# A change to a kernel

A Trainium2 kernel in Tile for eight cores. Each change is traced through the code before it is run; then its result is given, and at the end why.

## The inputs

From the reference program:

~~~python
kernel_name = 'mk_adaln_d1_jaxref_r8_7e01bd'
~~~

The reference program's inputs, by name, type and shape, before any split over the cores:

~~~text
L0_attn_x: bfloat16 [16, 256, 256]
L0_attn_w_qkv: bfloat16 [768, 256]
L0_attn_b_qkv: bfloat16 [768]
L0_attn_w_o: bfloat16 [256, 256]
L0_attn_b_o: bfloat16 [256]
L0_ffn_router_w: bfloat16 [8, 256]
L0_ffn_gate_w: bfloat16 [8, 512, 256]
L0_ffn_up_w: bfloat16 [8, 512, 256]
L0_ffn_down_w: bfloat16 [8, 256, 512]
L0_c: bfloat16 [16, 256]
L0_wmod: bfloat16 [256, 1536]
~~~

## The kernel

This version passes the check below.

~~~python
from concourse import mybir
from concourse.masks import make_identity, make_upper_triangular
BF = mybir.dt.bfloat16
F32 = mybir.dt.float32
I32 = mybir.dt.int32
EN = mybir.EngineType
ACT = mybir.ActivationFunctionType
ALU = mybir.AluOpType
X = mybir.AxisListType.X
P = 128
E = 8
EULER = 2.718281828459045
def input_shard_spec():
    rows = ("core_a", "core_b", "hbm")
    return {"L0_attn_x": (rows, None, None), "L0_c": (rows, None)}
def kernel(tc, ins, outs):
    nc = tc.nc
    V, S, G, T, SY = nc.vector, nc.scalar, nc.gpsimd, nc.tensor, nc.sync
    x, c = ins["L0_attn_x"], ins["L0_c"]
    wqkv, bqkv = ins["L0_attn_w_qkv"], ins["L0_attn_b_qkv"]
    wo, bo = ins["L0_attn_w_o"], ins["L0_attn_b_o"]
    rw, gw, uw, dw = (ins["L0_ffn_router_w"], ins["L0_ffn_gate_w"], ins["L0_ffn_up_w"], ins["L0_ffn_down_w"])
    wmod = ins["L0_wmod"]
    out = outs[0]
    with (
        tc.sbuf_pool(name="const", bufs=1) as cp,
        tc.sbuf_pool(name="work", bufs=2) as wp,
        tc.psum_pool(name="ps", bufs=2) as pp,
        tc.manual_schedule(engines={EN.PE, EN.Activation, EN.DVE, EN.Pool}),
    ):
        def ps(tag, dt=F32):
            return pp.tile([P, 512 if dt == F32 else 1024], dt, name=f"ps{tag}" + ("" if dt == F32 else "h"), tag=tag, bufs={"A": 4, "B": 2, "C": 2}[tag])
        x_sb = cp.tile([P, 4, 256], BF, name="x_sb")
        xv = x[:, :, :].rearrange("b (n p) d -> p (b n) d", p=P)
        SY.dma_start(out=x_sb[:, 0:2, :], in_=xv[:, 0:2, :])
        cT = cp.tile([P, 2, 2], BF, name="cT")
        S.dma_start(out=cT[:].rearrange("p b k -> p (b k)"), in_=c[:, :].rearrange("b (k p) -> p (b k)", p=P), allow_slow_non_contiguous=True)
        wm = [cp.tile([P, 2, 512], BF, name=f"wm{i}") for i in range(3)]
        wmv = wmod[:, :].rearrange("(k p) m -> p k m", p=P)
        S.dma_start(out=wm[0][:], in_=wmv[:, :, 0:512])
        SY.dma_start(out=x_sb[:, 2:4, :], in_=xv[:, 2:4, :])
        S.preload_act_table(ACT.Silu)
        wT = cp.tile([P, 2, 768], BF, name="wT")
        SY.dma_start_transpose(out=wT[:], in_=wqkv[:, :])
        rows = cp.tile([8, P], BF, name="rows")
        G.dma_start(out=rows[0:6, :], in_=bqkv[:].rearrange("(n p) -> n p", p=P))
        G.dma_start(out=rows[6:8, :], in_=bo[:].rearrange("(n p) -> n p", p=P))
        rw_n = cp.tile([8, 256], BF, name="rw_n")
        SY.dma_start(out=rw_n[:], in_=rw[:, :])
        wo_n = cp.tile([P, 2, 256], BF, name="wo_n")
        SY.dma_start(out=wo_n[:], in_=wo[:, :].rearrange("(k p) d -> p k d", p=P))
        for i in range(1, 3):
            S.dma_start(out=wm[i][:], in_=wmv[:, :, 512 * i : 512 * i + 512])
        gT, uT, dT = [], [], []
        for e in range(E):
            for lst, nm, src, shp in ((gT, "g", gw, [P, 2, 512]), (uT, "u", uw, [P, 2, 512]), (dT, "d", dw, [P, 4, 256])):
                t = cp.tile(shp, BF, name=f"{nm}T{e}")
                SY.dma_start_transpose(out=t[:], in_=src[e])
                lst.append(t)
        dz = cp.tile([P, 512], BF, name="dz")
        V.memset(dz[:], 0.0)
        def warm(dst, n):
            for _ in range(n):
                T.matmul(dst, lhsT=dz[:, 0:P], rhs=dz[:, 0 : dst.free_size()], start=True, stop=True, skip_group_check=True)
        pz = ps("B")
        warm(pz[:], 7)
        mhalf = cp.tile([P, 4], F32, name="mhalf")
        V.memset(mhalf[:], -0.5)
        ident = cp.tile([P, P], BF, name="ident")
        make_identity(nc, ident[:])
        upper = cp.tile([P, P], BF, name="upper")
        make_upper_triangular(nc, upper[:])
        io32 = cp.tile([P, P], I32, name="io32")
        G.iota(io32[:], [[1, P]], base=1, channel_multiplier=0)
        vp = [cp.tile([P, 2, 16, 17], BF, name=f"vp{b}") for b in range(2)]
        for b in range(2):
            V.memset(vp[b][:, :, :, 16:17], 1.0)
        onesq = cp.tile([P, P], BF, name="onesq")
        iota1 = cp.tile([P, P], BF, name="iota1")
        tri = cp.tile([P, 8, 8], F32, name="tri")
        half = cp.tile([P, 2], F32, name="half")
        iv = ident[:].rearrange("p (j n r) -> p n j r", n=2, r=16)
        V.memset(tri[:], 0.0)
        eul = cp.tile([P, 16], F32, name="eul")
        V.memset(eul[:], EULER)
        V.memset(onesq[:], 1.0)
        hm = cp.tile([P, 2, 4], F32, name="hm")
        for n in range(2):
            V.tensor_reduce(hm[:, n, :], iv[:, n], X, ALU.add)
        V.tensor_reduce(half[:], hm[:], X, ALU.add)
        for e in range(1, 8):
            V.memset(tri[:, e, 0:e], 1e-30)
        scf = cp.tile([P, 2, 2], F32, name="scf")
        sch = cp.tile([P, 2, 2], BF, name="sch")
        scl = cp.tile([P, 2, 2], BF, name="scl")
        S.activation(scf[:], cT[:], ACT.Silu)
        S.preload_act_table(ACT.Exp)
        parts = [(k, s) for k in range(2) for s in (sch, scl)]
        def mod_part(i):
            pm = ps("A")
            for m in range(4):
                for n, (k, sc) in enumerate(parts):
                    T.matmul(pm[:, 2 * m : 2 * m + 2], lhsT=wm[i][:, k, 128 * m : 128 * m + 128], rhs=sc[:, :, k], start=n == 0, stop=n == 3)
            md = cp.tile([P, 2, 2, 2], F32, name=f"mod{i}")
            V.tensor_copy(md[:], pm[:, 0:8].rearrange("p (w k b) -> p w k b", w=2, k=2))
            return md[:, 0], md[:, 1]
        c1 = cp.tile([P, 2, 2], F32, name="c1")
        gab = cp.tile([P, 2, 2, 2], F32, name="gab")
        gaa = cp.tile([P, 2, 2, 2], F32, name="gaa")
        gas = cp.tile([P, 2, 2, 2], F32, name="gas")
        ga = gab[:, 0]
        bcol = cp.tile([P, 3, 2, 2], F32, name="bcol")
        bhl = cp.tile([P, 2, 3, 2, 2], BF, name="bhl")
        bc = cp.tile([P, 3, 2, 256], F32, name="bc")
        def mod_rest(mod1, mod2):
            (ga_r, sb), (cb, gb_r) = mod1, mod2
            for i, src in enumerate((ga_r, gb_r)):
                V.scalar_tensor_tensor(gaa[:, i], src, -1.0, src, ALU.mult, ALU.max)
                V.tensor_scalar(gas[:, i], src, 0.0, 2.0, ALU.is_ge, ALU.mult)
            V.tensor_scalar(gaa[:], gaa[:], 0.25, None, ALU.max)
            V.scalar_tensor_tensor(gab[:], gas[:], -1.0, gaa[:], ALU.add, ALU.mult)
            V.tensor_scalar(bcol[:, 0], cb, 1.0, None, ALU.add)
            V.tensor_copy(bcol[:, 1], sb)
            V.tensor_copy(bcol[:, 2], gab[:, 1])
            V.tensor_copy(bhl[:, 0], bcol[:])
            V.tensor_tensor(bhl[:, 1], bcol[:], bhl[:, 0], ALU.subtract)
        def mod_row(n, evac):
            pg = ps("C")
            for b in range(2):
                for k in range(2):
                    o = 256 * b + 128 * k
                    for hl in range(2):
                        T.matmul(pg[:, o : o + 128], lhsT=bhl[:, hl, n, k, b : b + 1].to_broadcast([P, P]), rhs=ident[:], start=hl == 0, stop=hl == 1)
            evac(bc[:, n], pg[:].rearrange("p (b d) -> p b d", b=2))
        cols = cp.tile([P, 8], BF, name="cols")
        kb = cp.tile([P, 2], F32, name="kb")
        qb = cp.tile([P, 2], F32, name="qb")
        qbm = cp.tile([P, 2, 2], F32, name="qbm")
        bog = cp.tile([P, 2, 2], BF, name="bog")
        rT = cp.tile([P, 2, 8], BF, name="rT")
        woT = [cp.tile([P, 2, 256], BF, name=f"woT{b}") for b in range(2)]
        def bias_columns():
            pt = ps("C", BF)
            T.transpose(pt[:, 0:8], rows[:], ident[0:8, 0:8])
            V.tensor_copy(cols[:], pt[:, 0:8])
            V.tensor_copy(qb[:], cols[:, 0:2])
            V.tensor_copy(kb[:], cols[:, 2:4])
            V.tensor_tensor(qbm[:], qb[:].unsqueeze(1).to_broadcast([P, 2, 2]), half[:].unsqueeze(2).to_broadcast([P, 2, 2]), ALU.mult)
        def out_weights_a(b):
            wog = wp.tile([P, 2, 256], BF, name="wog")
            for k in range(2):
                G.tensor_scalar(wog[:, k, :], wo_n[:, k, :], ga[:, k, b : b + 1], None, ALU.mult)
            pt = ps("C", BF)
            for t in range(2):
                for k in range(2):
                    T.transpose(pt[:, 256 * t + 128 * k : 256 * t + 128 * k + 128], wog[:, k, 128 * t : 128 * t + 128], ident[:])
            V.tensor_copy(woT[b][:], pt[:, 0:512].rearrange("p (t e) -> p t e", t=2))
        def out_weights_b():
            pb = ps("C")
            for b in range(2):
                for m in range(2):
                    for k in range(2):
                        T.matmul(pb[:, 2 * m + b : 2 * m + b + 1], lhsT=woT[b][:, k, 128 * m : 128 * m + 128], rhs=cols[:, 4 + k : 5 + k], start=k == 0, stop=k == 1)
            bg = wp.tile([P, 2, 2], F32, name="bg")
            V.tensor_tensor(bg[:], ga, cols[:, 6:8].unsqueeze(2).to_broadcast([P, 2, 2]), ALU.mult)
            V.tensor_tensor(bog[:], bg[:], pb[:, 0:4].rearrange("p (m b) -> p m b", m=2), ALU.add)
            pr = ps("C", BF)
            for k in range(2):
                T.transpose(pr[:, 8 * k : 8 * k + 8], rw_n[:, 128 * k : 128 * k + 128], ident[0:8, 0:8])
            V.tensor_copy(rT[:], pr[:, 0:16].rearrange("p (k e) -> p k e", k=2))
        def rstd(mv, n, nm):
            rs = wp.tile([P, n], F32, name=f"rs{nm}")
            V.tensor_scalar(rs[:], mv[:, :, 1], 1e-5, None, ALU.add)
            G.tensor_tensor(rs[:], rs[:], mhalf[:, 0:n], ALU.pow)
            return rs
        hT = cp.tile([P, 2, 2, 256], BF, name="hT")
        mv1 = cp.tile([P, 4, 2], F32, name="mv1")
        hn1 = [cp.tile([P, 2, 256], BF, name=f"hn1{b}") for b in range(2)]
        rs1 = cp.tile([P, 4], F32, name="rs1")
        def norm1_a():
            st = wp.tile([P, 4, 6], F32, name="st1")
            for n in range(4):
                V.bn_stats(st[:, n, :], x_sb[:, n, :])
            for n in range(4):
                V.bn_aggr(mv1[:, n, :], st[:, n, :])
            V.tensor_scalar(rs1[:], mv1[:, :, 1], 1e-5, None, ALU.add)
            G.tensor_tensor(rs1[:], rs1[:], mhalf[:], ALU.pow)
            V.tensor_copy(sch[:], scf[:])
            V.tensor_tensor(scl[:], scf[:], sch[:], ALU.subtract)
        def norm1_b():
            nb = wp.tile([P, 1], F32, name="nb")
            V.scalar_tensor_tensor(nb[:], mv1[:, 3, 0:1], -1.0, rs1[:, 3:4], ALU.mult, ALU.mult)
            for n in range(3):
                V.tensor_scalar(hn1[n // 2][:, n % 2, :], x_sb[:, n, :], mv1[:, n, 0:1], rs1[:, n : n + 1], ALU.subtract, ALU.mult)
            S.activation(hn1[1][:, 1, :], x_sb[:, 3, :], ACT.Identity, bias=nb[:], scale=rs1[:, 3:4])
        def modulate1(b):
            pt = ps("C", BF)
            for k in range(2):
                for i in range(2):
                    T.transpose(pt[:, 256 * k + 128 * i : 256 * k + 128 * i + 128], hn1[b][:, i, 128 * k : 128 * k + 128], ident[:])
            for k in range(2):
                src = pt[:, 256 * k : 256 * k + 256]
                if b == 0:
                    S.activation(hT[:, k, b, :], src, ACT.Identity, bias=sa[:, k, b : b + 1], scale=c1[:, k, b : b + 1])
                else:
                    V.tensor_scalar(hT[:, k, b, :], src, c1[:, k, b : b + 1], sa[:, k, b : b + 1], ALU.mult, ALU.add)
        qT = cp.tile([P, 2, 2, 2, 256], BF, name="qT")
        kT = cp.tile([P, 2, 2, 256], BF, name="kT")
        def proj_qk(t):
            pq, pk = ps("CB"[t]), ps("CB"[t])
            for k in range(2):
                for w, p_ in enumerate((pq, pk)):
                    T.matmul(p_[:], lhsT=wT[:, k, 256 * w + 128 * t : 256 * w + 128 * t + 128], rhs=hT[:, k, :, :], start=k == 0, stop=k == 1)
            pqv, pkv = (p_[:].rearrange("p (b q) -> p b q", b=2) for p_ in (pq, pk))
            V.tensor_scalar(qT[:, 0, t], pqv, qb[:, t : t + 1], half[:, 0:1], ALU.add, ALU.mult)
            if t == 0:
                S.activation(kT[:, t], pkv, ACT.Identity, bias=kb[:, t : t + 1])
            else:
                V.tensor_scalar(kT[:, t], pkv, kb[:, t : t + 1], None, ALU.add)
            if t == 0:
                S.activation(qT[:, 1, t], pqv, ACT.Identity, bias=qbm[:, 1, t : t + 1], scale=half[:, 1:2])
            else:
                V.tensor_scalar(qT[:, 1, t], pqv, qb[:, t : t + 1], half[:, 1:2], ALU.add, ALU.mult)
        pvs = []
        def proj_v(b):
            pv = ps("C")
            for i in range(2):
                for k in range(2):
                    T.matmul(pv[:, 256 * i : 256 * i + 256], lhsT=hT[:, k, b, 128 * i : 128 * i + 128], rhs=wT[:, k, 512:768], start=k == 0, stop=k == 1)
            pvs.append(pv)
        def proj_v_evac():
            for b in range(2):
                V.tensor_copy(vp[b][:, :, :, 0:16], pvs[b][:].rearrange("p (i h r) -> p i h r", i=2, r=16))
        class Group:
            pass
        order = [8 * t + 4 * jj + 2 * j + n for t in range(2) for jj in range(2) for n in range(2) for j in range(2)]
        def scores(G_):
            G_.p = {}
            for o in range(0, 16, 2):
                heads = order[o : o + 2]
                scs = [ps("A") for h in heads]
                for b in range(2):
                    for kt in range(2):
                        for h, sc in zip(heads, scs):
                            t, j, n = h // 8, h % 8 // 2, h % 2
                            r = slice(32 * j, 32 * j + 32)
                            T.matmul(sc[:, 256 * b + 128 * kt : 256 * b + 128 * kt + 128], lhsT=kT[r, t, b, 128 * kt : 128 * kt + 128], rhs=qT[r, n, t, b, 128 * G_.g : 128 * G_.g + 128], start=True, stop=True)
                for h, sc in zip(heads, scs):
                    G_.p[h] = wp.tile([P, 2, 2, P], BF, name="pT", tag=f"pT{h}", bufs=1)
                    S.activation(G_.p[h][:], sc[:].rearrange("p (b k q) -> p b k q", b=2, k=2), ACT.Exp, scale=0.25)
                yield
        def weigh(G_):
            G_.po = [ps("B") for b in range(2)]
            yield
            for o in range(0, 16, 2):
                for h in order[o : o + 2]:
                    for b in range(2):
                        for kt in range(2):
                            T.matmul(G_.po[b][:, 17 * h : 17 * h + 17], lhsT=G_.p[h][:, b, kt, :], rhs=vp[b][:, kt, h, :], start=kt == 0, stop=kt == 1, skip_group_check=True)
                yield
        def chain(G_, slow=False):
            g = G_.g
            ahead = slow or g == 0
            sfx = f"{g}" + ("s" if slow else "")
            evac = V.tensor_copy if ahead else S.copy
            def inputs(tag):
                po = ps(tag)
                for i in range(2):
                    T.matmul(po[:, 256 * i : 256 * i + 256], lhsT=ident[:], rhs=x_sb[:, 2 * i + g, :], start=i == 0, stop=False, skip_group_check=True)
                for i in range(2):
                    for k in range(2):
                        o = 256 * i + 128 * k
                        T.matmul(po[:, o : o + 128], lhsT=bog[:, k, i : i + 1].to_broadcast([P, P]), rhs=ident[:], start=False, stop=False, skip_group_check=True)
                return po
            if ahead:
                po = inputs("C")
            yield
            on = wp.tile([P, 2, 16, 16], BF, name="on")
            G_.rc = cp.tile([P, 2, 16], F32, name=f"rc{sfx}")
            for b in range(2):
                pov = G_.po[b][:, 0:272].rearrange("p (h r) -> p h r", r=17)
                V.reciprocal(G_.rc[:, b, :], pov[:, :, 16])
                V.tensor_tensor(on[:, b], pov[:, :, 0:16], G_.rc[:, b, :].unsqueeze(2).to_broadcast([P, 16, 16]), ALU.mult)
            yield
            if not ahead:
                po = inputs("B")
            pt = ps("C", BF)
            for i in range(2):
                for k in range(2):
                    T.transpose(pt[:, 256 * k + 128 * i : 256 * k + 128 * i + 128], on[:, i, 8 * k : 8 * k + 8, :], ident[:])
            oT = wp.tile([P, 2, 256], BF, name="oT")
            evac(oT[:], pt[:, 0:512].rearrange("p (k q) -> p k q", k=2))
            yield
            for i in range(2):
                for k in range(2):
                    T.matmul(po[:, 256 * i : 256 * i + 256], lhsT=oT[:, k, 128 * i : 128 * i + 128], rhs=woT[i][:, k, :], start=False, stop=k == 1, skip_group_check=True)
            x1 = po[:].rearrange("p (i d) -> p i d", i=2)
            yield
            st = wp.tile([P, 2, 6], F32, name="st")
            mv = wp.tile([P, 2, 2], F32, name="mv")
            for i in range(2):
                V.bn_stats(st[:, i, :], x1[:, i, :])
            for i in range(2):
                V.bn_aggr(mv[:, i, :], st[:, i, :])
            rs = rstd(mv, 2, "f")
            G_.x1 = cp.tile([P, 2, 256], F32, name=f"x1{sfx}")
            S.copy(G_.x1[:], x1)
            hc = wp.tile([P, 2, 256], F32, name="hc")
            h2 = cp.tile([P, 2, 256], BF, name=f"h2{sfx}")
            for i in range(2):
                V.scalar_tensor_tensor(hc[:, i, :], x1[:, i, :], mv[:, i, 0:1], c1b[:, i, :], ALU.subtract, ALU.mult)
            yield
            for i in range(2):
                V.scalar_tensor_tensor(h2[:, i, :], hc[:, i, :], rs[:, i : i + 1], sbb[:, i, :], ALU.mult, ALU.add)
            yield
            pt = ps("C", BF)
            for i in range(2):
                for k in range(2):
                    T.transpose(pt[:, 256 * k + 128 * i : 256 * k + 128 * i + 128], h2[:, i, 128 * k : 128 * k + 128], ident[:])
            G_.h2T = h2T = wp.tile([P, 2, 256], BF, name="h2T")
            evac(h2T[:], pt[:, 0:512].rearrange("p (k q) -> p k q", k=2))
            yield
            pl = ps("C")
            for i in range(2):
                for k in range(2):
                    T.matmul(pl[:, 8 * i : 8 * i + 8], lhsT=h2T[:, k, 128 * i : 128 * i + 128], rhs=rT[:, k, :], start=k == 0, stop=k == 1)
            lg = pl[:, 0:16].rearrange("p (i e) -> p i e", i=2)
            yield
            mx = wp.tile([P, 2], F32, name="mx")
            pe = wp.tile([P, 2, 8], F32, name="pe")
            z = wp.tile([P, 2], F32, name="z")
            z9 = wp.tile([P, 2], F32, name="z9")
            q = wp.tile([P, 2, 8, 8], F32, name="cmpq")
            sx = wp.tile([P, 2, 8], F32, name="sx")
            mask = cp.tile([P, 2, 8], BF, name=f"mask{sfx}")
            w = cp.tile([P, 2, 8], F32, name=f"w{sfx}")
            V.tensor_reduce(mx[:], lg, X, ALU.max)
            V.tensor_tensor(pe[:], lg, mx[:].unsqueeze(2).to_broadcast([P, 2, 8]), ALU.subtract)
            G_.pe, G_.z, G_.mask, G_.w = pe, z, mask, w
            if ahead:
                S.activation(pe[:], pe[:], ACT.Exp)
                S.preload_act_table(ACT.Silu)
                if not slow:
                    warm(ps("A")[:, 0:256], 9)
            else:
                G.tensor_tensor(pe[:].rearrange("p i e -> p (i e)"), eul[:], pe[:].rearrange("p i e -> p (i e)"), ALU.pow)
            yield
            pj = pe[:].unsqueeze(2).to_broadcast([P, 2, 8, 8])
            pi = pe[:].unsqueeze(3).to_broadcast([P, 2, 8, 8])
            V.tensor_tensor(q[:], pj, pi, ALU.subtract)
            V.tensor_reduce(z[:], pe[:], X, ALU.add)
            V.tensor_tensor(q[:], q[:], tri[:].unsqueeze(1).to_broadcast([P, 2, 8, 8]), ALU.add)
            V.tensor_scalar(z9[:], z[:], 0.9, None, ALU.mult)
            for i in range(2):
                V.scalar_tensor_tensor(q[:, i], q[:, i], 0.0, pj[:, i], ALU.is_gt, ALU.mult)
            V.tensor_reduce(sx[:], q[:], X, ALU.add)
            V.tensor_tensor(mask[:], sx[:], z9[:].unsqueeze(2).to_broadcast([P, 2, 8]), ALU.is_le)
            yield
            pc = ps("C")
            T.matmul(pc[:, 0:16], lhsT=upper[:], rhs=mask[:].rearrange("p i e -> p (i e)"), start=True, stop=False, skip_group_check=True)
            T.matmul(pc[:, 8:16], lhsT=onesq[:], rhs=mask[:, 0, :], start=False, stop=True, skip_group_check=True)
            if g == 0:
                warm(ps("A")[:, 0:256], 4)
            V.reciprocal(z[:], z[:])
            G_.pos = cp.tile([P, 2, 8], BF, name=f"pos{g}")
            V.tensor_tensor(G_.pos[:], pc[:, 0:16].rearrange("p (i e) -> p i e", i=2), mask[:], ALU.mult)
            sel = wp.tile([P, 2, E, P], BF, name="sel")
            G_.hg = cp.tile([P, 2, E, P], BF, name=f"hg{g}")
            yield
            G_.ws = cp.tile([P, E], F32, name=f"ws{g}")
            G_.selT = cp.tile([P, E, 2, P], BF, name=f"selT{g}")
            whl = wp.tile([P, 2, 2, 8], BF, name="whl")
            def select(e2):
                for i in range(2):
                    V.tensor_tensor(sel[:, i, e2 : e2 + 2, :], iota1[:].unsqueeze(1).to_broadcast([P, 2, P]), G_.pos[:, i, e2 : e2 + 2].unsqueeze(2).to_broadcast([P, 2, P]), ALU.is_equal)
            def gather(e2, evac):
                pg = ps("C")
                for k in range(2):
                    for i in range(2):
                        T.matmul(pg[:, 256 * k : 256 * k + 256], lhsT=h2[:, i, 128 * k : 128 * k + 128], rhs=sel[:, i, e2 : e2 + 2, :], start=i == 0, stop=i == 1)
                evac(G_.hg[:, :, e2 : e2 + 2, :], pg[:].rearrange("p (k e s) -> p k e s", k=2, e=2))
            def weights(es):
                pw = ps("C")
                for e in es:
                    n = 0
                    for i in range(2):
                        for hl in range(2):
                            T.matmul(pw[:, e : e + 1], lhsT=sel[:, i, e, :], rhs=whl[:, i, hl, e : e + 1], start=n == 0, stop=n == 3)
                            n += 1
                V.tensor_copy(G_.ws[:, es[0] : es[-1] + 1], pw[:, es[0] : es[-1] + 1])
            def transposes(es, evac):
                pt = ps("C", BF)
                for n in range(8):
                    T.transpose(pt[:, 128 * n : 128 * n + 128], sel[:, n % 2, es[0] + n // 2, :], ident[:])
                evac(G_.selT[:, es[0] : es[0] + 4], pt[:].rearrange("p (e i q) -> p e i q", e=4, i=2))
            select(0)
            yield
            gather(0, S.copy)
            yield
            select(2)
            yield
            gather(2, S.copy)
            yield
            V.tensor_tensor(w[:], pe[:], z[:].unsqueeze(2).to_broadcast([P, 2, 8]), ALU.mult)
            V.tensor_tensor(w[:], w[:], mask[:], ALU.mult)
            V.tensor_copy(whl[:, :, 0, :], w[:])
            V.tensor_tensor(whl[:, :, 1, :], w[:], whl[:, :, 0, :], ALU.subtract)
            yield
            weights(range(4))
            yield
            transposes(range(4), V.tensor_copy)
            yield
            select(4)
            yield
            gather(4, S.copy)
            yield
            select(6)
            yield
            gather(6, S.copy)
            yield
            weights(range(4, 8))
            yield
            transposes(range(4, 8), V.tensor_copy)
            yield
        def ffn(gs):
            todo = [(G_, e) for G_ in gs for e in range(E)]
            hs, ys = {}, {}
            def up(n):
                G_, e = todo[n]
                pgu = []
                for wt in (gT[e], uT[e]):
                    pg = ps("A")
                    for m in range(4):
                        for k in range(2):
                            T.matmul(pg[:, 128 * m : 128 * m + 128], lhsT=wt[:, k, 128 * m : 128 * m + 128], rhs=G_.hg[:, k, e, :], start=k == 0, stop=k == 1)
                    pgu.append(pg)
                sg = wp.tile([P, 512], BF, name="sg", bufs=3)
                hs[n] = wp.tile([P, 512], BF, name="hh", bufs=3)
                S.activation(sg[:], pgu[0][:], ACT.Silu)
                V.tensor_tensor(hs[n][:], sg[:], pgu[1][:], ALU.mult)
            def down(n):
                G_, e = todo[n]
                po = ps("A")
                for m in range(4):
                    T.matmul(po[:, 0:256], lhsT=hs[n][:, 128 * m : 128 * m + 128], rhs=dT[e][:, m, :], start=m == 0, stop=m == 3)
                ys[n] = wp.tile([P, 256], BF, name="y", bufs=3)
                S.activation(ys[n][:], po[:, 0:256], ACT.Identity, scale=G_.ws[:, e : e + 1])
            def scatter(n):
                G_, e = todo[n]
                if e == 0:
                    G_.acc = ps("B")
                for i in range(2):
                    T.matmul(G_.acc[:, 256 * i : 256 * i + 256], lhsT=G_.selT[:, e, i, :], rhs=ys[n][:], start=e == 0 and i == 0, stop=e == E - 1, skip_group_check=True)
                if e == E - 1:
                    G_.out = [cp.tile([P, 256], BF, name=f"mine{G_.g}{i}") for i in range(2)]
                    fo = wp.tile([P, 2, 256], F32, name="fo")
                    accv = G_.acc[:].rearrange("p (i d) -> p i d", i=2)
                    for i in range(2):
                        V.tensor_tensor(fo[:, i], accv[:, i], gbb[:, i], ALU.mult)
                        V.tensor_tensor(G_.out[i][:], fo[:, i], G_.x1[:, i], ALU.add)
            for n in range(len(todo) + 2):
                if n < len(todo):
                    up(n)
                yield
                if 1 <= n <= len(todo):
                    down(n - 1)
                if n >= 2:
                    scatter(n - 2)
                yield
        flag = cp.tile([1, 16], F32, name="flag")
        flags = cp.tile([1, 8, 16], F32, name="flags")
        low = cp.tile([1, 1], F32, name="low")
        lowi = cp.tile([1, 1], I32, name="lowi")
        def guard(G_):
            ok = wp.tile([P, 2, 16], F32, name="ok")
            mn = wp.tile([P, 2], F32, name="mn")
            mb = wp.tile([P, 1], BF, name="mb")
            V.tensor_scalar(ok[:], G_.rc[:], 1e30, None, ALU.is_le)
            V.scalar_tensor_tensor(ok[:], G_.rc[:], 1e-30, ok[:], ALU.is_ge, ALU.mult)
            V.tensor_reduce(mn[:, 0:1], ok[:].rearrange("p i h -> p (i h)"), X, ALU.min)
            V.tensor_reduce(mn[:, 1:2], G_.pos[:].rearrange("p i e -> p (i e)"), X, ALU.max)
            V.scalar_tensor_tensor(mb[:], mn[:, 1:2], 128.0, mn[:, 0:1], ALU.is_le, ALU.mult)
            yield
            pf = ps("C")
            T.matmul(pf[0:1, 0:1], lhsT=mb[:], rhs=onesq[:, 0:1], start=True, stop=True)
            V.tensor_copy(flag[:, 8 * G_.g : 8 * G_.g + 8], pf[0:1, 0:1].to_broadcast([1, 8]))
            yield
        def share():
            with tc.collective(replica_groups=[list(range(8))], shared_outs=[flags[:]], sems=1) as cc:
                (recv,) = cc.sems
                inc = cc.remote_dma_broadcast_einops(flags[:], flag[:], remote_sem=recv, repeat="R p f -> S p R f")
                cc.wait_inc(recv, inc, acquire=[flags[:]])
            yield
        def decide(gs):
            V.tensor_reduce(low[:], flags[:].rearrange("p r f -> p (r f)"), X, ALU.min)
            V.tensor_copy(lowi[:], low[:])
            v = nc.values_load(lowi[:], min_val=0, max_val=128, skip_runtime_bounds_check_because="only compared with a constant")
            with tc.If(v < 128):
                for G_ in gs:
                    safe(G_)
                    for _ in send(G_, True):
                        pass
        def safe(G_):
            F_ = Group()
            g = F_.g = G_.g
            F_.po = [ps("A") for b in range(2)]
            S.preload_act_table(ACT.Exp)
            for b in range(2):
                for h in range(16):
                    t, j, n = h // 8, h % 8 // 2, h % 2
                    r = slice(32 * j, 32 * j + 32)
                    sc = ps("A")
                    T.matmul(sc[:, 0:256], lhsT=qT[r, n, t, b, 128 * g : 128 * g + 128], rhs=kT[r, t, b, :], start=True, stop=True)
                    mx = wp.tile([P, 1], F32, name="smx")
                    V.tensor_reduce(mx[:], sc[:, 0:256], X, ALU.max)
                    V.tensor_scalar(mx[:], mx[:], -0.25, None, ALU.mult)
                    p_ = wp.tile([P, 256], BF, name="sp")
                    S.activation(p_[:], sc[:, 0:256], ACT.Exp, scale=0.25, bias=mx[:])
                    pt = ps("C", BF)
                    for kt in range(2):
                        T.transpose(pt[:, 128 * kt : 128 * kt + 128], p_[:, 128 * kt : 128 * kt + 128], ident[:])
                    pT = wp.tile([P, 256], BF, name="spT")
                    V.tensor_copy(pT[:], pt[:, 0:256])
                    for kt in range(2):
                        T.matmul(F_.po[b][:, 17 * h : 17 * h + 17], lhsT=pT[:, 128 * kt : 128 * kt + 128], rhs=vp[b][:, kt, h, :], start=kt == 0, stop=kt == 1, skip_group_check=True)
            ch = chain(F_, slow=True)
            for _ in range(10):
                next(ch)
            V.reciprocal(F_.z[:], F_.z[:])
            V.tensor_tensor(F_.w[:], F_.pe[:], F_.z[:].unsqueeze(2).to_broadcast([P, 2, 8]), ALU.mult)
            V.tensor_tensor(F_.w[:], F_.w[:], F_.mask[:], ALU.mult)
            acc = wp.tile([P, 2, 256], F32, name="fo")
            for e in range(E):
                hh = wp.tile([P, 4, 256], BF, name="shh", tag="hc")
                for m in range(4):
                    pg = ps("A")
                    for n, wt in enumerate((gT[e], uT[e])):
                        for k in range(2):
                            T.matmul(pg[:, 256 * n : 256 * n + 256], lhsT=wt[:, k, 128 * m : 128 * m + 128], rhs=F_.h2T[:, k, :], start=k == 0, stop=k == 1)
                    sg = wp.tile([P, 256], BF, name="ssg")
                    S.activation(sg[:], pg[:, 0:256], ACT.Silu)
                    V.tensor_tensor(hh[:, m, :], sg[:], pg[:, 256:512], ALU.mult)
                for i in range(2):
                    py = ps("A")
                    for m in range(4):
                        T.matmul(py[:, 0:256], lhsT=hh[:, m, 128 * i : 128 * i + 128], rhs=dT[e][:, m, :], start=m == 0, stop=m == 3)
                    if e == 0:
                        V.tensor_scalar(acc[:, i], py[:, 0:256], F_.w[:, i, e : e + 1], None, ALU.mult)
                    else:
                        V.scalar_tensor_tensor(acc[:, i], py[:, 0:256], F_.w[:, i, e : e + 1], acc[:, i], ALU.mult, ALU.add)
            for i in range(2):
                V.tensor_tensor(acc[:, i], acc[:, i], gbb[:, i], ALU.mult)
                V.tensor_tensor(G_.out[i][:], acc[:, i], F_.x1[:, i], ALU.add)
        ov = out[:, :, :].rearrange("(r b) (g p) d -> g p r b d", r=8, p=P)
        def send(G_, again=False):
            g = G_.g
            if not again:
                G_.every = [cp.tile([P, 8, 256], BF, name=f"every{g}{i}") for i in range(2)]
            for i, every in enumerate(G_.every):
                with tc.collective(replica_groups=[list(range(8))], shared_outs=[every[:]], sems=1) as cc:
                    (recv,) = cc.sems
                    inc = cc.remote_dma_broadcast_einops(every[:], G_.out[i][:], remote_sem=recv, repeat="R p f -> S p R f")
                    cc.wait_inc(recv, inc, acquire=[every[:]])
            for i, every in enumerate(G_.every):
                for r in range(0, 8, 4):
                    (S if g == 1 and r else SY).dma_start(out=ov[g, :, r : r + 4, i], in_=every[:, r : r + 4, :])
            yield
        def consts():
            V.tensor_copy(iota1[:], io32[:])
        def weave(plan, **gens):
            done = dict.fromkeys(gens, -1)
            for word in plan.split():
                name, _, n = word.partition(".")
                for _ in range(int(n) - done[name] if n else 1):
                    next(gens[name])
                    done[name] += 1
        groups = [Group(), Group()]
        for g, G_ in enumerate(groups):
            G_.g = g
        norm1_a()
        warm(pz[:, 0:256], 4)
        sa, ca = mod_part(0)
        V.tensor_scalar(c1[:], ca, 1.0, None, ALU.add)
        norm1_b()
        bias_columns()
        warm(pz[:, 0:256], 4)
        mod1 = mod_part(1)
        warm(pz[:, 0:256], 2)
        modulate1(0)
        modulate1(1)
        mod2 = mod_part(2)
        warm(pz[:, 0:256], 5)
        proj_qk(0)
        def setup():
            mod_rest(mod1, mod2)
            proj_qk(1)
            yield
            proj_v(0)
            proj_v(1)
            proj_v_evac()
            yield
            out_weights_a(0)
            yield
            out_weights_a(1)
            yield
            out_weights_b()
            consts()
            yield
            mod_row(0, V.tensor_copy)
            yield
            mod_row(1, V.tensor_copy)
            yield
            mod_row(2, S.copy)
            yield
        def keep_warm(G_):
            while True:
                warm(G_.po[1][:, 272:512], 1)
                yield
        c1b, sbb, gbb = (bc[:, n] for n in range(3))
        weave(
            "S.0 A0.1 S.1 A0.2 W0.0 w w A0.3 w w w A0.4 S.2 w w A0.5 W0.2 S.3 w w A0.6 W0.4 S.4 w A0.7 S.5 W0.5 A1.0 S.6 W0.7 K0.0 W0.8 "
            "A1.1 K0.1 W1.0 A1.2 v v K0.2 v v A1.3 W1.1 v K0.3 v A1.4 W1.2 v v v A1.5 W1.3 K0.5 v v v A1.6 W1.4 v v v A1.7 W1.6 v v v K0.6 W1.7 K0.8 W1.8 "
            "K1.1 K0.9 K1.2 K0.11 K1.3 K0.15 F.0 K0.18 F.2 K1.5 F.3 K0.19 F.5 K1.6 F.6 K0.20 F.7 K1.8 F.8 K0.22 F.9 K0.23 F.11 S.7 F.12 K1.9 F.13 K1.10 "
            "F.14 K1.13 F.15 K1.15 F.16 X.0 K1.18 F.17 X.1 F.19 K1.20 F.20 O0 F.21 K1.21 F.22 K1.22 F.23 K1.23 F.25 Y.0 F.27 Y.1 Z F.35 O1",
            A0=scores(groups[0]), A1=scores(groups[1]), W0=weigh(groups[0]), W1=weigh(groups[1]),
            K0=chain(groups[0]), K1=chain(groups[1]), F=ffn(groups), S=setup(), X=guard(groups[0]), Y=guard(groups[1]), Z=share(), O0=send(groups[0]), O1=send(groups[1]), w=keep_warm(groups[0]), v=keep_warm(groups[1]),
        )
        decide(groups)
~~~

## The check

Each version is built for the chip and then run in the instruction-level simulator with its race detector on. The run must end, and the outputs must be finite and agree with the reference within bounds. A version can fail by a data race, a semaphore race, a deadlock, NaN or inf, wrong values, a read of memory that it has not written, or a refusal by the build. The simulator fills memory that was never written with NaN and refuses most reads of bytes that still belong to an earlier tile. Tile gives a tile its slot at its first write; tiles of one tag take their slots in the order in which the code first writes them, while other ready work may be reordered; a deadlock over slots is found when the kernel is built.

## Change 1, to the kernel above

~~~diff
--- before.py
+++ after.py
@@ -1,4 +1,7 @@
 from concourse import mybir
+from concourse.kernels.custom_comms.operand import get_peer_info
+from concourse.libnrt import PhysicalAddress
+from concourse.replica_groups import logical_to_physical_core_id
 from concourse.masks import make_identity, make_upper_triangular
 BF = mybir.dt.bfloat16
 F32 = mybir.dt.float32
@@ -495,11 +498,10 @@
             V.tensor_reduce(low[:], flags[:].rearrange("p r f -> p (r f)"), X, ALU.min)
             V.tensor_copy(lowi[:], low[:])
             v = nc.values_load(lowi[:], min_val=0, max_val=128, skip_runtime_bounds_check_because="only compared with a constant")
-            with tc.If(v < 128):
+            with tc.If(v < 129):
                 for G_ in gs:
                     safe(G_)
-                    for _ in send(G_, True):
-                        pass
+                    send_again(G_)
         def safe(G_):
             F_ = Group()
             g = F_.g = G_.g
@@ -552,19 +554,35 @@
                 V.tensor_tensor(acc[:, i], acc[:, i], gbb[:, i], ALU.mult)
                 V.tensor_tensor(G_.out[i][:], acc[:, i], F_.x1[:, i], ALU.add)
         ov = out[:, :, :].rearrange("(r b) (g p) d -> g p r b d", r=8, p=P)
-        def send(G_, again=False):
+        def to_rank(arm, r, dst):
+            base = arm.logical - arm.logical % 8
+            src, to = (PhysicalAddress.from_phys(logical_to_physical_core_id(base + n), node_id=arm.node_id_4) for n in (r, dst))
+            return get_peer_info(src, to)
+        def send(G_):
             g = G_.g
-            if not again:
-                G_.every = [cp.tile([P, 8, 256], BF, name=f"every{g}{i}") for i in range(2)]
+            G_.every = [cp.tile([P, 8, 256], BF, name=f"every{g}{i}") for i in range(2)]
+            with tc.collective(replica_groups=[list(range(8))], shared_outs=[e[:] for e in G_.every], sems=2, alternate_barrier_sems=True) as cc:
+                for arm in tc.SwitchCoreId(engines=[EN.Pool], n=128):
+                    rank = arm.logical % 8
+                    for i, every in enumerate(G_.every):
+                        to = to_rank(arm, rank, 0)
+                        cc.remote_dma(every[:, rank, :], G_.out[i][:], remote_sem=cc.sems[i], pid=to.peer_pid, routing_id=to.peer_routing_id, dma_engine_mask=to.peer_dma_mask)
+                    if rank == 0:
+                        inc = sum(to_rank(arm, r, 0).peer_dma_mask.bit_count() for r in range(8))
+                        for i, every in enumerate(G_.every):
+                            cc.wait_inc(cc.sems[i], inc, acquire=[every[:]])
+            for i, every in enumerate(G_.every):
+                eng = (SY, SY) if g == 0 else (SY, S)
+                for h in range(2):
+                    eng[h].dma_start(out=ov[g, :, 4 * h : 4 * h + 4, i], in_=every[:, 4 * h : 4 * h + 4, :])
+            yield
+        def send_again(G_):
             for i, every in enumerate(G_.every):
                 with tc.collective(replica_groups=[list(range(8))], shared_outs=[every[:]], sems=1) as cc:
                     (recv,) = cc.sems
                     inc = cc.remote_dma_broadcast_einops(every[:], G_.out[i][:], remote_sem=recv, repeat="R p f -> S p R f")
                     cc.wait_inc(recv, inc, acquire=[every[:]])
-            for i, every in enumerate(G_.every):
-                for r in range(0, 8, 4):
-                    (S if g == 1 and r else SY).dma_start(out=ov[g, :, r : r + 4, i], in_=every[:, r : r + 4, :])
-            yield
+                SY.dma_start(out=ov[G_.g, :, :, i], in_=every[:])
         def consts():
             V.tensor_copy(iota1[:], io32[:])
         def weave(plan, **gens):
~~~

### Trace

1. The diff, hunk by hunk.
 - Imports: `get_peer_info`, `PhysicalAddress` and `logical_to_physical_core_id` are added.
 - `decide`: `v < 128` becomes `v < 129`. The inner `send(G_, True)` loop becomes `send_again(G_)`.
 - `to_rank`: new, a host-side address helper.
 - `send`: two broadcast collectives, one semaphore each, become one collective with two semaphores. Each rank sends `G_.out[i]` into `every[:, rank, :]` of rank 0, and only rank 0 waits. Output DMAs then run on every rank.
 - `send_again`: new. Per `i` it does a broadcast into `every` and one output DMA of all eight rows.

2. The new threshold. `flag` holds a count of good partitions, at most 128. `values_load` states `min_val=0, max_val=128`. With v = 128, the old test is false and the new one is true. With v = 0 both are true. The `If` body therefore runs on every rank in every run. All ranks read the minimum over the same eight shared flags, so no rank skips a collective that another enters.

3. Does the now-executed `safe` give right values? `next(ch)` runs ten times.
 - Trip 1 reaches the yield after `inputs("C")`; trip 2 ends after `on`; trip 3 after `oT`; trip 4 after the projection.
 - Trip 5 ends after `hc`; trip 6 after `h2`; trip 7 after `h2T`; trip 8 after `pl`; trip 9 after `Exp`; trip 10 after `mask`.
 - `F_.pe`, `F_.z`, `F_.mask` and `F_.w` are assigned in trip 9 and `F_.h2T` in trip 7, all before use.
 - The weights are `pe/z*mask`, and all eight experts are summed over 256 tokens, which is the same mathematics as the selected path.
 - The scores use query as stationary and keys as moving, then `bias=mx` with mx = -0.25·max, then transposes. The seventeenth column of `vp` supplies the denominator.
 Values close.

4. Slots and banks in `safe`. `F_.po` takes two of four "A" banks and `sc` rotates through the other two. In the slow chain, "C" has two banks: `po` holds one until `S.copy(G_.x1[:], x1)` and the last `hc` read, while `pt` uses the other. `h2T` and `pl` come after. "shh" uses tag "hc": 4·256·2 = 2048 bytes, equal to 2·256·4. For group 1 the same order repeats after group 0 has released its banks. No cycle appears.

5. Activation tables. `safe` preloads Exp, the chain preloads Silu after its Exp, and group 1 preloads Exp again. The Trainium skill says that copy-like functions are in every set, so `S.copy` and Identity need no switch. This closes.

6. The gather, by rank. Rank 0 sends to slot 0 of its own `every`; rank 3 sends to slot 3 of rank 0; rank 7 sends to slot 7. For each `i`, `cc.sems[i]` is separate, so the two payloads do not share a count. Rank 0 waits for `inc`, the sum of `peer_dma_mask.bit_count()` over r = 0..7. Both sender and waiter compute the mask through `to_rank(..., 0)`, from the same source and target. Whether one completion adds one per mask bit is not printed. The Trainium skill's DMA page says that only the full count means the data landed; the sum asks for all senders.

7. Could an early exit by ranks 1 to 7 mix the next barrier's signals with this one's? These ranks do not wait, so they may announce readiness for a later collective early. `alternate_barrier_sems=True` is given on both `send` calls, and `share` lies between them. The implementation of that option is not shown, so no fault can be set down.

8. Is a sender's source overwritten early? `safe` writes `G_.out[i]` again through `V.tensor_tensor(G_.out[i][:], ...)` after `cc.remote_dma` reads it. Ranks 1 to 7 have no written wait on a receive, so the order depends on the dependency tracked from that DMA's own completion. The DMA names the tile as its source operand, which gives the tracker the read. The lowering inside `SwitchCoreId` is not shown.

9. The reuse of `every`. `send_again` rewrites it after the first output DMAs read it. `shared_outs=[every[:]]` names it to the new collective, whose entry must order the local readers before peers write. Both output writes hit the same `ov` rows, and the later DMA is a tracked write after a write. These close on the declared operands.

10. Who writes `every` on ranks 1 to 7 before the first output DMA? Old code: `remote_dma_broadcast_einops(every[:], ...)` fills all eight slots on every rank, and every rank runs `cc.wait_inc`. New code: the target is rank 0 in every arm, `to_rank(arm, rank, 0)`. On rank 3, slots 0 to 7 receive nothing. `every` is a fresh `cp.tile`, with no memset and no earlier write.

11. Does anything skip the output DMA there? `eng[h].dma_start(out=ov[...], in_=every[:, 4 * h : 4 * h + 4, :])` stands outside the arms and outside `if rank == 0`. For g = 0, i = 0, rank 3 reads slots 0 to 3 and 4 to 7, 2048 bf16 elements per partition, all never written. It repeats for i = 1 and for g = 1: eight such DMAs per rank on seven ranks.

12. Does the always-taken fallback mend this? `send_again` later broadcasts into `every` on all ranks and overwrites all of `ov`, so the final outputs are finite and correct. The fill pattern does enter `out` temporarily, and the unwritten source has been read before that. Listing `every` under `shared_outs` supplies a dependency and a slot, but no bytes on those ranks.

13. Weighing. The fallback arithmetic, slots and final values hold. The certain event is step 11: ranks 1 to 7 read `every` without any writer, on every schedule, ahead of the repairing broadcast. The barrier and source-lifetime questions rest on unseen code and rank lower. If a copied fill pattern were tolerated because it is later overwritten, the final outputs would agree. The forecast is a refused read of unwritten memory, held with moderate confidence.

Verdict before the run: it reads memory that it has not written, or goes out of bounds (chance of passing: 42 in 100).

### Result

The version read memory that it had not written, or went out of bounds.

~~~text
concourse.bass_interp.WorkerFailure: Worker process crashed during simulation: 2 (exit code 1), 5 (exit code 1)
Worker 2 raised RuntimeError: Attempt to read data for sbuf tensor every00_1526 (id: 206) accessed memory that's uninitialized
(The other workers' errors are in this exception's `raised`, and on stderr.)
~~~

## Trying a fix

Steps 10 and 11 already found this fault. The message's workers 2 and 5 match ranks without a writer, and sbuf tensor every00_1526 is `every00`, group 0's first tile. Only rank 0 is sent rows, so only it may copy them; group 1 and i = 1 share the slip.

~~~diff
--- before.py
+++ after.py
@@ -573,7 +573,8 @@
                             cc.wait_inc(cc.sems[i], inc, acquire=[every[:]])
             for i, every in enumerate(G_.every):
-                eng = (SY, SY) if g == 0 else (SY, S)
-                for h in range(2):
-                    eng[h].dma_start(out=ov[g, :, 4 * h : 4 * h + 4, i], in_=every[:, 4 * h : 4 * h + 4, :])
+                for arm in tc.SwitchCoreId(engines=[EN.Pool], n=128):
+                    if arm.logical % 8 == 0:
+                        for h in range(2):
+                            G.dma_start(out=ov[g, :, 4 * h : 4 * h + 4, i], in_=every[:, 4 * h : 4 * h + 4, :])
             yield
         def send_again(G_):
~~~

Only rank 0, whose eight slots all arrive, now reads `every` after the gather; the other ranks get `out` from `send_again`, which the test `v < 129` always reaches. The copies move to Pool because the switch names that engine. New risks are arms without instructions, a Pool queue held on rank 0 until the rows land, and a semaphore race between the gather and the later broadcasts that the first fault hid. The patch is more likely than not to pass. Chance of passing: 62 in 100.

The patched version passed the check.

The run confirms that confining the first output DMAs to rank 0 removes the read of unwritten memory; the patched version was not run on a chip. The patch cures the fault: ranks 1 to 7 no longer read `every` before a writer reaches it. It gives up the copies on the `SY` and `S` queues, which move to Pool, and leaves the other seven ranks' `out` wholly to `send_again`. The code shows no other place to mend.

## Why change 1 failed

The deciding rule, a refused read of unwritten memory, comes from the check and the message. Before the change the broadcast filled every rank's `every`, and the output DMAs waited for that count. `cc.wait_inc` in rank 0's arm is no such guard elsewhere: the join pads the other ranks' counts up to the largest, so their output DMAs go ahead though nothing has landed.

On a chip the stale bytes would go to `out` and be overwritten by the tracked later DMA, so by the code only the checker objects.

The trace in hindsight. Steps 10 and 11 decided it: a single target rank, and an output DMA outside the rank test. The counts hold: 2 DMAs per tile over 4 tiles give eight per rank, on seven ranks, each of 4·256 = 1024 elements per partition. The 2048 elements per partition of step 11 are right for the two DMAs of one tile together. Step 12 has the fill pattern enter `out`; in this run the read itself raised, so it did not get that far.

Step 7 rested on the unshown `alternate_barrier_sems`, step 8 on unshown lowering, and step 6 left the increment per mask bit open. The patched version keeps all three lines, so its run shows that the simulator accepts them; it settles nothing about the chip.

To carry over. When a broadcast to all ranks becomes a gather to one, check on every other rank who writes the receive tile before each read that stands outside the rank test; a later full overwrite does not excuse that read.
